# A change to a kernel

A Trainium2 kernel in raw Bass. Each change is traced through the code before it is run; then its result is given, and at the end why.

## The inputs

The reference program's inputs, by name, type and shape:

~~~text
x: float32 [8, 256, 256]
ctx_512: float32 [8, 120, 128]
L0_xattn_Wq: float32 [256, 256]
L0_xattn_bq: float32 [256]
L0_xattn_Wk: float32 [128, 256]
L0_xattn_bk: float32 [256]
L0_xattn_Wv: float32 [128, 256]
L0_xattn_bv: float32 [256]
L0_xattn_Wo: float32 [256, 256]
L0_xattn_bo: float32 [256]
L0_ffn_w_gate: float32 [1024, 256]
L0_ffn_w_up: float32 [1024, 256]
L0_ffn_w_down: float32 [256, 1024]
L1_xattn_ln1_g: float32 [256]
L1_xattn_ln1_b: float32 [256]
L1_xattn_ln2_g: float32 [256]
L1_xattn_ln2_b: float32 [256]
L1_xattn_a1_wq: float32 [16, 256, 32]
L1_xattn_a1_wk: float32 [16, 256, 32]
L1_xattn_a1_wv: float32 [16, 256, 32]
L1_xattn_a1_li1_w: float32 [512, 256]
L1_xattn_a1_li1_b: float32 [256]
L1_xattn_a1_lnx_g: float32 [256]
L1_xattn_a1_lnx_b: float32 [256]
L1_xattn_a1_lny_g: float32 [256]
L1_xattn_a1_lny_b: float32 [256]
L1_xattn_a1_ln3_g: float32 [256]
L1_xattn_a1_ln3_b: float32 [256]
L1_xattn_a1_li2_w: float32 [256, 1024]
L1_xattn_a1_li2_b: float32 [1024]
L1_xattn_a1_li3_w: float32 [1024, 256]
L1_xattn_a1_li3_b: float32 [256]
L1_xattn_a2_wq: float32 [16, 256, 32]
L1_xattn_a2_wk: float32 [16, 128, 32]
L1_xattn_a2_wv: float32 [16, 128, 32]
L1_xattn_a2_li1_w: float32 [512, 256]
L1_xattn_a2_li1_b: float32 [256]
L1_xattn_a2_lnx_g: float32 [256]
L1_xattn_a2_lnx_b: float32 [256]
L1_xattn_a2_lny_g: float32 [128]
L1_xattn_a2_lny_b: float32 [128]
L1_xattn_a2_ln3_g: float32 [256]
L1_xattn_a2_ln3_b: float32 [256]
L1_xattn_a2_li2_w: float32 [256, 1024]
L1_xattn_a2_li2_b: float32 [1024]
L1_xattn_a2_li3_w: float32 [1024, 256]
L1_xattn_a2_li3_b: float32 [256]
L1_ffn_W1: float32 [8, 256, 1024]
L1_ffn_W2: float32 [8, 1024, 256]
L1_ffn_Wg: float32 [256, 8]
L1_ffn_bg: float32 [8]
~~~

## The kernel

This version passes the check below. Parts that the changes do not touch are left out, as marked.

~~~python
from contextlib import ExitStack
import concourse.bass as bass
from concourse import mybir
F32 = mybir.dt.float32
BF16 = mybir.dt.bfloat16
F32R = mybir.dt.float32r
I32 = mybir.dt.int32
ALU = mybir.AluOpType
ACT = mybir.ActivationFunctionType
AX = mybir.AxisListType
P = 128
B, S, D = 8, 256, 256
C2, KV = 128, 120
HEADS = 16
D0, D1 = D // HEADS, 32
HD = HEADS * D1
INNER = 1024
E = 8
T = S // P
KC = D // P
HC = INNER // P
TILES = B * T
TOKENS = B * S
NP = B // 2
PT_TILES = 2 * T
PS = 2 * S
PS_KV = 2 * KV
EPS = 1e-5
UNIT = 2 * P
UNITS = TOKENS // UNIT + E - 1
BLOCKS = UNITS * T
# ... lines 32 to 37 stand in the diff
    ctx = ExitStack()
    with ctx:
# ... lines 40 to 42 left out
        x5_all = nc.dram_tensor("x5_rows", [TOKENS, D], F32).ap()
        x_rows = ins["x"].rearrange("b s n -> (b s) n")
# ... lines 45 to 48 left out
        onesf = sb("onesf", [P, P])
# ... lines 50 to 54 left out
        onehot = sb("onehot", [P, TILES, E], BF16)
# ... lines 56 to 65 left out
        maxT = layer("maxT", [P, S], F32R)
        max_rows = layer("max_rows", [P, T, P])
        half_ones = layer("half_ones", [P, 2, 32])
        mean_w = layer("mean_w", [P, 3]); scale_w = layer("scale_w", [P, 3]); asum = layer("asum", [P, 3])
# ... lines 70 to 82 left out
        BC = ["L0_xattn_bv", "L0_xattn_bo", "L1_xattn_ln1_g", "L1_xattn_ln1_b", "L1_xattn_ln2_g", "L1_xattn_ln2_b",
              "L1_xattn_a1_li1_b", "L1_xattn_a1_li3_b", "L1_xattn_a2_li1_b", "L1_xattn_a2_li3_b"]
        bvec = layer("bvec", [P, len(BC), D])
# ... lines 86 to 118 left out
        raw = [view(y_all[:].rearrange("p t n -> p (t n)"), 0, [2048]), view(y_all[:].rearrange("p t n -> p (t n)"), 2048, [2048]),
               view(r_k, 3840, [2048])]
        tern = [view(r_q, 4096 + 1024 * k, [2048], BF16) for k in range(3)]
        wgT, wuT = view(r_k, 6144, [KC, INNER], BF16), view(r_k, 7168, [KC, INNER], BF16)
        wdT = view(r_v, 7168, [HC, D], BF16)
        PT = view(r_a, 0, [4, 2 * S])
        PM = view(r_a, 2048, [4, 2, P])
        MX = max_rows[:]
        OS = [view(r_a, 3328 + 1024 * k, [2, 2 * S]) for k in range(2)]
        TS = view(r_a, 5376, [2 * S])
        RT = [view(r_a, at, [2 * S]) for at in (5888, 2048)]
        XHB = view(r_a, 0, [PT_TILES, D])
        N1 = view(r_a, 1024, [PT_TILES, D], BF16)
        N1T = view(r_a, 1536, [KC, PS], BF16)
        SG = view(r_a, 2048, [2, 512])
        HH = [view(r_a, 3072 + 1024 * k, [INNER]) for k in range(2)]
        N2 = [view(r_a, 5120 + 512 * k, [INNER], BF16) for k in range(2)]
        N2T = [view(r_a, 6144 + 512 * k, [HC, P], BF16) for k in range(2)]
        XHC = [view(r_a, at, [PT_TILES, D]) for at in (7168, 0)]
# ... lines 138 to 142 left out
        XB = [view(r_a, 1024 * k, [PT_TILES, D]) for k in range(2)]
        XH3 = view(r_a, 2048, [PT_TILES, D])
        XHQ = view(r_a, 3072, [PT_TILES, D])
# ... lines 146 to 152 left out
        wq0, wk0, wv0 = view(r_w, 0, [KC, D]), view(r_w, 512, [D]), view(r_w, 768, [D])
        wo0 = view(r_w, 1024, [KC, D])
        W1 = {"wq": view(r_w, 1536, [KC, HD]), "wk": view(r_w, 2560, [KC, HD]), "wv": view(r_w, 3584, [KC, HD])}
        W2 = {"wq": view(r_a, 8384, [KC, HD]), "wk": view(r_a, 9408, [1, HD]), "wv": view(r_a, 9920, [1, HD])}
# ... lines 157 to 165 stand in the diff
        def sa(at, n, rows=P):
            return small[0:rows, at:at + n]
# ... lines 168 to 174 stand in the diff
                 "dve_chain", "pool_chain", "var_ready", "rstd_ready",
                 "ctxT_done", "ctxT_ready", "kv0_done", "km_ready", "vm_ready", "xh_ready", "xT_done", "ft_ready", "q0_done", "q0_ready",
                 "wsum_ready", "wtot_done", "wtot_used", "scaled", "rounded", "tern_ready", "ternT_done", "ternT_ready",
                 "s_done", "max_ready", "maxT_done", "maxT_ready", "z_done", "exp_done", "pm_ready", "pv_done", "os_ready", "rt_ready", "oT_ready",
                 "xbo_ready", "wo_done", "wo_used", "n1_ready", "n1T_done", "n1T_ready", "gu_done", "silu_done", "hh_done",
                 "hq_ready", "n2_ready", "n2T_done", "n2T_ready", "dn0_done", "x3_ready",
                 "c_xh_ready", "c_xT_done", "c_ftx_ready", "c_fty_ready", "c_done", "c_ready", "y_li1_ready",
                 "li1_done", "xb_ready", "yb_ready", "xh3_ready", "x3T_done", "ft3_ready", "xhq_ready", "xqT_done", "ftq_ready",
                 "r_done", "r_ready", "dn_done", "y_ready", "cxh_ready", "cyT_done", "cyT_ready", "d_lid_ready",
                 "x5_ready", "logits_done", "lg_ready", "x_pre_ready"]
        sem = {n: layer_sems.enter_context(nc.semaphore(n)) for n in NAMES}
        UNIT_OF = {}
        for a in ("L0", "a1", "a2"):
            per = COUNT[a] // B
            for i in range(COUNT[a]):
                UNIT_OF[FIRST[a] + i] = (a, i // per, i % per)
        def queries(n, j, x, t=None):
# ... lines 192 to 194 left out
            at = (b % 2) * S
            return q[:, m, at:at + S] if t is None else q[:, m, at + t * P:at + (t + 1) * P]
        def keys(n, j, x=None):
# ... lines 198 to 201 left out
            if a == "a1":
                k = KT[b // 2][32 * j:32 * j + 32]
                at = (b % 2) * S
                return k[:, m, at:at + S] if x is None else k[:, m, at + (1 - x) * P:at + (2 - x) * P]
# ... lines 206 to 213 left out
        def attended_rows(n):
            a, b, m = UNIT_OF[n]
            q = slice((b % 2) * S, (b % 2 + 1) * S)
# ... lines 217 to 219 left out
            return (QT0 if a == "L0" else QT)[b // 2][:, m, q], OS[n % 2][:, 0, 0:S], RT[n % 2][:, 0:S]
        def nkeys(n):
            return P if UNIT_OF[n][0] == "a1" else KV
        def column(n, x):
            return slice(S * x, S * (x + 1)) if n is None or UNIT_OF[n][0] == "a1" else slice(PS_KV * x, PS_KV * (x + 1))
        with nc.Block() as block:
            @block.sync
            def _(sp):
                def load(name, dst, src):
                    sp.dma_start(dst, src).then_inc(sem[name], 16)
                def chunked(n):
                    return ins[n].rearrange("(c p) n -> p c n", p=P)
                def heads(name, n, dst):
                    for c in range(ins[n].shape[1] // P):
                        load(name, dst[:, c, :].rearrange("p (h d) -> p h d", h=HEADS),
                             ins[n][:, c * P:(c + 1) * P, :].rearrange("h p d -> p h d"))
                def x_load(p):
                    load(f"x_loaded{p}", X[p], x_rows[PS * p:PS * (p + 1), :].rearrange("(t q) n -> q t n", q=P))
                load("ctx_loaded", CT[0:KV], ins["ctx_512"].rearrange("b k n -> k b n"))
                x_load(0)
                load("w0_loaded", wk0, ins["L0_xattn_Wk"])
                load("w0_loaded", wv0, ins["L0_xattn_Wv"])
                load("w0_loaded", wq0, chunked("L0_xattn_Wq"))
# ... lines 243 to 255 stand in the diff
                for n in ("wq", "wk", "wv"):
                    heads("a1_loaded", f"L1_xattn_a1_{n}", W1[n])
                sp.wait_ge(sem["c_done"], 12 * NP)
                for n in ("li1", "li2", "li3"):
                    load("li_a1_loaded", LI["a1"][n], chunked(f"L1_xattn_a1_{n}_w"))
                load("ctx2_loaded", CT2[0:KV], ins["ctx_512"].rearrange("b k n -> k b n"))
# ... lines 262 to 264 left out
                for n in ("li1", "li2", "li3"):
                    load("li_a2_loaded", LI["a2"][n], chunked(f"L1_xattn_a2_{n}_w"))
# ... lines 267 to 272 left out
            def _(pool):
# ... lines 274 to 279 left out
                def rstd(tiles=PT_TILES, twice=False):
# ... lines 281 to 283 left out
                    v = sa(at + 48, 2 * tiles).rearrange("p (t k) -> p t k", k=2)[:, :, 1]
                    ve = sa(at + 64, tiles)
                    pool.wait_ge(sem["var_ready"], norms)
                    if twice:
                        link(pool.tensor_tensor(ve, v, onepe[:, 0:tiles], ALU.mult))
# ... lines 289 to 291 left out
                    pool.tensor_tensor(sa(at + 72, tiles), ve, neghalf[:, 0:tiles], ALU.pow).then_inc(sem["rstd_ready"], 1)
                pool.memset(small[:], 0.0)
                pool.memset(epst[:], EPS)
                pool.memset(neghalf[:], -0.5)
                pool.memset(onepe[:], 1.0 + EPS)
                pool.memset(eps2[:], EPS * EPS)
                pool.memset(neg_magic[:], -MAGIC)
                for m in (ident, identb):
                    pool.memset(m[:], 0.0)
                for m in (strict, onesb, onesf, own16):
# ... lines 302 to 324 left out
                last.then_inc(sem["masks_ready"], 1)
                rstd()
# ... lines 327 to 333 stand in the diff
                    pool.tensor_tensor(dst, o, r, ALU.mult).then_inc(sem["oT_ready"], 1)
                for i in range(L0_UNITS):
                    scaled(i, i + 1)
# ... lines 337 to 345 left out
                def causal(n, h):
                    pool.wait_ge(sem["exp_done"], 2 * n + h + 1)
                    for x in range(2):
                        q0 = S * x + (1 - x) * P
# ... lines 350 to 353 left out
                def add_li1(t, a):
                    pool.tensor_tensor(y_all[:, t, :], y_all[:, t, :], bvec[:, BC.index(f"L1_xattn_{a}_li1_b"), :], ALU.add
                                       ).then_inc(sem["y_li1_ready"], 1)
                n0 = FIRST["a1"]
# ... lines 358 to 367 left out
                pool.wait_ge(sem["d_lid_ready"], 1)
# ... lines 369 to 376 left out
                for t in range(TILES):
# ... lines 378 to 380 left out
                    pool.wait_ge(sem["y_li1_ready"], TILES + t + 1)
# ... lines 382 to 393 left out
            def _(dve):
                chain = norms = 0
                def step(ins_):
                    nonlocal chain
                    ins_.then_inc(sem["dve_chain"], 1)
                    chain += 1
                    dve.wait_ge(sem["dve_chain"], chain)
# ... lines 401 to 413 left out
                def rstd_of(k, t, rows=P):
                    return sa(LN_W * (k % 4) + 72 + t, 1, rows)
                def apply(dst, src, k, rows=P, tiles=PT_TILES):
                    dve.wait_ge(sem["rstd_ready"], k + 1)
                    for t in range(tiles):
                        ins_ = dve.tensor_scalar(dst[0:rows, t, :], src[0:rows, t, :], mean_of(k, t, rows), rstd_of(k, t, rows),
                                                 ALU.subtract, ALU.mult)
                    return ins_
                def gained(tmp, dst, src, k, n):
                    g, b = (bvec[:, BC.index(f"L1_xattn_{n}_{e}"), :] for e in ("g", "b"))
                    dve.wait_ge(sem["var_ready"], k + 1)
                    for t in range(PT_TILES):
                        ins_ = dve.scalar_tensor_tensor(tmp[:, t, :], src[:, t, :], mean_of(k, t), g, ALU.subtract, ALU.mult)
                    step(ins_)
                    dve.wait_ge(sem["rstd_ready"], k + 1)
                    for t in range(PT_TILES):
                        ins_ = dve.scalar_tensor_tensor(dst[:, t, :], tmp[:, t, :], rstd_of(k, t), b, ALU.mult, ALU.add)
                    step(ins_)
                dve.wait_ge(sem["const_ready"], 1)
                dve.wait_ge(sem["x_loaded0"], 16)
# ... lines 434 to 437 left out
                for x in range(2):
                    ins_ = dve.tensor_scalar(sel[:, x, :], onesf[:], sel_col[:, x:x + 1], None, ALU.mult)
# ... lines 440 to 442 left out
                for m in range(KC):
                    ins_ = dve.tensor_tensor(bk_mask[:, 2 * m:2 * m + 2], par_mask[:], pv("L0_xattn_bk", m).to_broadcast([P, 2]),
                                             ALU.mult)
                ins_.then_inc(sem["bkm_ready"], 1)
                for p in range(NP):
# ... lines 448 to 450 left out
                    if p + 1 < NP:
                        dve.wait_ge(sem[f"x_loaded{p + 1}"], 16)
# ... lines 453 to 463 stand in the diff
                            VM[0:KV, 2 * p:2 * p + 2, :, par, par * D0:(par + 1) * D0],
                            ps[0:KV, 6, :].rearrange("p (b a k d) -> p b a k d", b=2, k=2, d=D0)[:, :, :, par, :],
                            bvec[0:KV, BC.index("L0_xattn_bv"), :].rearrange("p (o a k d) -> p o a k d", o=1, k=2, d=D0
# ... lines 467 to 478 stand in the diff
                    nm = sa(NMX, 8 * pp)
                    dve.wait_ge(sem["s_done"], 4 * n + 4)
                    src = bank(n % 2, 0, 4)
# ... lines 482 to 488 left out
                    dve.tensor_tensor(low, nm, high, ALU.subtract).then_inc(sem["max_ready"], 1)
                def normalise(n):
                    a, b, m = UNIT_OF[n]
                    w = 2 * S if a == "a2" else S
# ... lines 493 to 496 left out
                    rec = sa(RS, w // d)
                    step(dve.reciprocal(rec, TS[:, 0:w].rearrange("p (k d) -> p k d", d=d)[:, :, 0]))
                    if a == "a1":
                        step(dve.transpose(RT[0][:, 0:w], rec.rearrange("p (k o) -> p k o", o=1).to_broadcast([P, w // d, d])))
                        dst, o, _ = attended_rows(n)
                        dve.tensor_tensor(dst, o, RT[0][:, 0:w], ALU.mult).then_inc(sem["oT_ready"], 1)
                    else:
                        if n >= 2:
                            dve.wait_ge(sem["oT_ready"], n - 1)
                        dve.transpose(RT[n % 2][:, 0:w], rec.rearrange("p (k o) -> p k o", o=1).to_broadcast([P, w // d, d])
                                      ).then_inc(sem["rt_ready"], 1)
                def attention(a, between):
# ... lines 509 to 525 stand in the diff
                    step(dve.tensor_scalar(su, am, EPS, 1.0 / 127.0, ALU.max, ALU.mult))
                    step(dve.reciprocal(sc, su))
                def front_sum(p):
                    dve.wait_ge(sem["wo_done"], p + 1)
                    dve.wait_ge(sem["xbo_ready"], p + 1)
                    ins_ = dve.tensor_tensor(X[p].rearrange("p (k t) n -> p k (t n)", k=2), bank(1, 0, 2),
                                             X[p].rearrange("p (k t) n -> p k (t n)", k=2), ALU.add)
                    ins_.then_inc(sem["wo_used"], 1)
                    dve.wait_ge(sem["wo_used"], p + 1)
                    return stats(X[p])
# ... lines 536 to 543 stand in the diff
                    dve.tensor_scalar(N1, XHB, -MAGIC, 127.0, ALU.add, ALU.min).then_inc(sem["n1_ready"], 1)
                def gated(p, i):
                    g = PT_TILES * p + i
                    for j in range(2):
# ... lines 548 to 554 stand in the diff
                    dve.tensor_scalar(sa(SD + i, 1), sa(SU2, 1), mean_w[:, 2:3], None, ALU.mult)
                    dve.tensor_scalar(HH[g % 2], HH[g % 2], sa(SC2, 1), MAGIC, ALU.mult, ALU.add).then_inc(sem["hq_ready"], 1)
                def down_sum(p, i):
                    dve.wait_ge(sem["dn0_done"], PT_TILES * p + i + 1)
                    dve.scalar_tensor_tensor(X[p][:, i, :], bank(1, 2)[:, (i % 2) * D:(i % 2 + 1) * D], sa(SD + i, 1), X[p][:, i, :],
                                             ALU.mult, ALU.add).then_inc(sem["x3_ready"], 1)
                def project_inputs(p):
                    dve.wait_ge(sem["x3_ready"], PT_TILES * (p + 1))
                    k = stats(X[p])
                    if p >= 2:
                        dve.wait_ge(sem["c_xT_done"], p - 1)
                    gained(XHC[p % 2], Y[p], X[p], k, "ln1")
                    k = stats(Y[p])
                    apply(XHC[p % 2], Y[p], k).then_inc(sem["c_xh_ready"], 1)
                k = front_sum(0)
# ... lines 570 to 587 stand in the diff
                    dve.wait_ge(sem["li1_done"], at + i + 1)
                    dve.wait_ge(sem["y_li1_ready"], PT_TILES * (at + i + 1))
# ... lines 590 to 592 left out
                    ins_ = dve.tensor_tensor(XB[i % 2].rearrange(flat, k=2), bank(0, 0, 2), Y[i].rearrange(flat, k=2), ALU.add)
# ... lines 594 to 602 left out
                for i in range(NP + 1):
                    if i < NP:
                        normed_sum(i, 0)
                    if i >= 1:
# ... lines 607 to 610 left out
                        ins_ = dve.tensor_tensor(Y[p].rearrange(flat, k=2), bank(1, 2, 2), Y[p].rearrange(flat, k=2), ALU.add)
# ... lines 612 to 620 left out
                def choose(p):
                    dve.wait_ge(sem["logits_done"], p + 1)
                    lg, eq = (sa(at, PT_TILES * E).rearrange("p (t e) -> p t e", t=PT_TILES) for at in (LG, EQ))
                    mx, idx = (sa(at, PT_TILES).rearrange("p (t o) -> p t o", o=1).to_broadcast([P, PT_TILES, E]) for at in (LMX, IDX))
# ... lines 625 to 635 left out
                for i in range(NP + 2):
                    if i < NP:
                        normed_sum(i, NP)
                    if 1 <= i <= NP:
# ... lines 640 to 643 left out
                        ins_ = dve.tensor_tensor(X[p].rearrange(flat, k=2), bank(1, 2, 2), X[p].rearrange(flat, k=2), ALU.add)
# ... lines 645 to 653 left out
            def _(act):
                act.wait_ge(sem["pvT_done"], 1)
                act.activation(pvec[:], ps[:, 7, 0:ncol], ACT.Copy).then_inc(sem["pv_ready"], 1)
                for p in range(NP):
                    act.wait_ge(sem["ctxT_done"], p + 1)
                    act.activation(CTT[:, PS_KV * p:PS_KV * (p + 1)], ps[:, 4, 0:PS_KV], ACT.Copy).then_inc(sem["ctxT_ready"], 1)
                    act.wait_ge(sem["xT_done"], p + 1)
                    act.activation(FTA[p % 2], ps[:, 0:2, :], ACT.Copy).then_inc(sem["ft_ready"], 1)
# ... lines 662 to 664 left out
                    for m in range(2):
                        for par in range(2):
                            k = 2 * m + par
                            ins_ = act.activation(KM0[:, k, 2 * p:2 * p + 2, :],
                                                  ps[:, 5, PS_KV * m:PS_KV * (m + 1)].rearrange("p (b k) -> p b k", b=2),
                                                  ACT.Identity, bias=bk_mask[:, k:k + 1], scale=par_mask[:, par:par + 1])
                    ins_.then_inc(sem["km_ready"], 1)
                    act.wait_ge(sem["q0_done"], p + 1)
# ... lines 673 to 681 stand in the diff
                def exponentials(n):
                    nk = nkeys(n)
                    scale = float(D0) ** -0.5 if UNIT_OF[n][0] == "L0" else float(D1) ** -0.5
                    act.wait_ge(sem["z_done"], 4 * n + 4)
                    for x in range(2):
                        act.activation(PT[0:nk, 2 * x:2 * x + 2, :], bank(n % 2, 2 * x, 2)[0:nk], ACT.Exp, scale=scale
                                       ).then_inc(sem["exp_done"], 1)
                def out_copy(n):
                    w = 2 * S if UNIT_OF[n][0] == "a2" else S
# ... lines 691 to 693 left out
                    act.activation(OS[n % 2][:, :, 0:w], bank(n % 2, 0, 2)[:, :, 0:w], ACT.Copy).then_inc(sem["os_ready"], 1)
                def attention(a, between):
                    for i in range(COUNT[a] + 1):
                        if i < COUNT[a]:
                            max_copy(FIRST[a] + i)
                        if i >= 1:
                            out_copy(FIRST[a] + i - 1)
                        if i < COUNT[a]:
# ... lines 702 to 709 stand in the diff
                for k, dst in ((0, wgT), (1, wuT)):
                    act.wait_ge(sem["ternT_done"], k + 1)
                    for i in range(KC):
                        act.activation(dst[:, i, :], ps[:, 2 * k + i, :].bitcast(BF16), ACT.Copy).then_inc(sem["ternT_ready"], 1)
                act.wait_ge(sem["ternT_done"], 3)
                for c in range(KC):
                    act.activation(wdT[:, :, c * P:(c + 1) * P], ps[:, 6 + c, :].bitcast(BF16).rearrange("p (i o) -> p i o", i=HC),
# ... lines 717 to 723 stand in the diff
                    for j in range(2):
# ... lines 725 to 731 stand in the diff
                    act.activation(N2[g % 2], HH[g % 2], ACT.Identity, bias=neg_magic[:], scale=1.0).then_inc(sem["n2_ready"], 1)
                def whole_copy(p, i):
                    g = PT_TILES * p + i
                    act.wait_ge(sem["n2T_done"], g + 1)
                    if g >= 2:
                        act.wait_ge(sem["dn0_done"], g - 1)
# ... lines 738 to 745 stand in the diff
                    silu(p, 2)
                    whole(p, 1)
                    whole_copy(p, 1)
# ... lines 749 to 758 stand in the diff
                    return ins_
                def a1_inputs(p):
# ... lines 761 to 764 left out
                for p in range(NP):
                    for k in range(12):
# ... lines 767 to 770 left out
                        act.activation(dst, ps[:, 2 + (12 * p + k) % 6, :], ACT.Copy).then_inc(sem["c_ready"], 1)
# ... lines 772 to 778 left out
                def ff_inputs(p, at, a):
                    act.wait_ge(sem["x3T_done"], at + p + 1)
                    gained_copy(FT3, ps[:, 2:4, :], f"L1_xattn_{a}_ln3_g", f"L1_xattn_{a}_ln3_b").then_inc(sem["ft3_ready"], 1)
                def hidden(a):
                    for m in range(HC):
                        src = piece_ready()
                        act.activation(HT[:, m, :], src, ACT.Gelu, bias=pv(f"L1_xattn_{a}_li2_b", m), scale=1.0
                                       ).then_inc(sem["r_ready"], 1)
                for p in range(NP):
                    act.wait_ge(sem["cyT_done"], p + 1)
                    act.activation(CYT[:, PS_KV * p:PS_KV * (p + 1)], ps[:, 2 + p % 2, 0:PS_KV], ACT.Identity,
                                   bias=pv("L1_xattn_a2_lny_b", 0), scale=pv("L1_xattn_a2_lny_g", 0)).then_inc(sem["cyT_ready"], 1)
                for p in range(NP):
                    for h in range(2):
                        src = piece_ready()
                        act.activation(KT2[p][:, 2 * h:2 * h + 2, :, :],
                                       src[:, 0:2 * PS_KV].rearrange("p (m b k) -> p m b k", m=2, b=2), ACT.Copy
                                       ).then_inc(sem["r_ready"], 1)
                    for b in range(2):
                        src = piece_ready()
                        act.activation(V2[2 * p + b][0:KV, :], src[0:KV, :], ACT.Copy).then_inc(sem["r_ready"], 1)
                for i in range(1, NP + 2):
# ... lines 801 to 807 left out
                    if i >= 2:
                        for m in range(4):
                            src = piece_ready()
                            act.activation(QT[i - 2][:, m, :], src, ACT.Copy).then_inc(sem["r_ready"], 1)
                attention("a2", lambda i: None)
                for i in range(1, NP + 2):
                    if i <= NP:
                        ff_inputs(i - 1, NP, "a2")
                    if i >= 2:
                        act.wait_ge(sem["xqT_done"], NP + i - 1)
                        act.activation(FTQ, ps[:, 2:4, :], ACT.Copy).then_inc(sem["ftq_ready"], 1)
# ... lines 819 to 821 left out
            def _(pe):
# ... lines 823 to 828 left out
                def ctx_transposes(p):
                    if p == 0:
                        pe.wait_ge(sem["ctx_loaded"], 16)
# ... lines 832 to 836 left out
                def keys_values(p):
                    pe.wait_ge(sem["ctxT_ready"], p + 1)
                    if p == 0:
                        pe.wait_ge(sem["w0_loaded"], 16 * 3)
# ... lines 841 to 846 left out
                    for b in range(2):
                        ins_ = pe.matmul(ps[0:KV, 6, D * b:D * (b + 1)], c[:, KV * b:KV * (b + 1)], wv0, start=True, stop=True)
# ... lines 849 to 863 left out
                pe.wait_ge(sem["pv_loaded"], 16 * len(PP))
                pe.transpose(ps[:, 7, 0:ncol], pv_rows[0:ncol, :], ident[0:ncol, 0:ncol]).then_inc(sem["pvT_done"], 1)
                for p in range(NP):
                    ctx_transposes(p)
# ... lines 868 to 879 stand in the diff
                        pe.wait_ge(sem["os_ready"], n - 1)
                    for t in range(T):
                        for j in range(4):
                            o = bank(n % 2, j)
# ... lines 884 to 893 left out
                def max_transposes(n):
                    pe.wait_ge(sem["max_ready"], n + 1)
# ... lines 896 to 901 stand in the diff
                    pe.wait_ge(sem["maxT_ready"], n + 1)
                    for x in range(2):
                        for j in range(4):
                            pe.matmul(bank(n % 2, j)[0:nk, column(None, x)], keys(n, j, x), queries(n, j, x), start=True, stop=False,
                                      tile_position=(32 * j, 0))
                        for j in range(4):
                            ins_ = pe.matmul(bank(n % 2, j)[0:nk, column(None, x)], sel[32 * j:32 * j + 32, 0 if a == "a1" else x, 0:nk],
# ... lines 909 to 911 left out
                def weights_of(n, j, x):
                    return PT[0:nkeys(n), j, S * x:S * (x + 1)]
                def sums(n):
                    a = UNIT_OF[n][0]
                    for h in range(2):
                        pe.wait_ge(sem["exp_done"], 2 * n + h + 1)
                        for x in range(2):
                            ones = half_ones[0:KV, x, :] if a == "L0" else onesf[0:nkeys(n), 0:32]
                            at = S * x if a == "a2" else 0
                            for j in (2 * h, 2 * h + 1):
                                pe.matmul(bank(n % 2, 1)[32 * j:32 * j + 32, at:at + S], ones, weights_of(n, j, x),
                                          start=(a == "a2" or x == 0), stop=(a == "a2" or x == 1), tile_position=(0, 32 * j))
                def weighted(n):
                    a = UNIT_OF[n][0]
                    o = bank(n % 2, 0)
                    if a == "a1":
                        for x, q0, masked, start, stop in ((0, P, 1, True, True), (0, 0, 0, True, False), (1, 0, 1, False, True)):
                            if masked:
                                pe.wait_ge(sem["pm_ready"], 2 * (n - FIRST["a1"]) + 2)
# ... lines 931 to 934 left out
                    else:
                        for x in range(2):
                            at = S * x if a == "a2" else 0
                            for j in range(4):
                                ins_ = pe.matmul(o[32 * j:32 * j + 32, at:at + S], values(n, j, x), weights_of(n, j, x),
                                                 start=(a == "a2" or x == 0), stop=(a == "a2" or x == 1), tile_position=(0, 32 * j))
                    ins_.then_inc(sem["pv_done"], 1)
                def attention(a):
                    n0, n1 = FIRST[a], FIRST[a] + COUNT[a]
                    for n in range(n0, n1 + 1):
                        if n < n1:
# ... lines 946 to 950 left out
                        if n < n1:
# ... lines 952 to 954 left out
                        if n < n1:
                            shifted_scores(n)
                pe.wait_ge(sem["q0_ready"], NP)
# ... lines 958 to 964 stand in the diff
                    for t in range(PT_TILES):
                        for c in range(chunks):
                            ins_ = pe.matmul(o[:, t // 2, (t % 2) * D:(t % 2 + 1) * D], src[:, c, t * P:(t + 1) * P], w[:, c, :],
                                             start=(c == 0), stop=(c == chunks - 1))
                    return ins_
                def output(p):
                    if p >= 1:
                        pe.wait_ge(sem["wo_used"], p)
                    pe.wait_ge(sem["oT_ready"], 4 * p + 4)
# ... lines 974 to 982 stand in the diff
                    ins_.then_inc(sem["n1T_done"], 1)
                def gate_up(p, i):
                    g = PT_TILES * p + i
                    if i == 0:
                        pe.wait_ge(sem["n1T_ready"], p + 1)
                    for j in range(2):
                        if g >= 1:
                            pe.wait_ge(sem["hh_done"], 2 * g + j - 1)
                        for k, w in enumerate((wgT, wuT)):
                            for c in range(KC):
                                ins_ = pe.matmul(bank(0, 2 * j + k), N1T[:, c, i * P:(i + 1) * P], w[:, c, j * 512:(j + 1) * 512],
                                                 start=(c == 0), stop=(c == KC - 1))
                        ins_.then_inc(sem["gu_done"], 1)
# ... lines 996 to 1004 stand in the diff
                        ins_ = pe.transpose(o[:, c * P:(c + 1) * P], N2[g % 2][:, c * P:(c + 1) * P], identb[:])
                    ins_.then_inc(sem["n2T_done"], 1)
                def down(p, i):
                    g = PT_TILES * p + i
                    pe.wait_ge(sem["n2T_ready"], g + 1)
                    if g >= 1:
                        pe.wait_ge(sem["x3_ready"], g)
                    for c in range(HC):
                        ins_ = pe.matmul(bank(1, 2)[:, (i % 2) * D:(i % 2 + 1) * D], N2T[g % 2][:, c, :], wdT[:, c, :],
                                         start=(c == 0), stop=(c == HC - 1))
                    ins_.then_inc(sem["dn0_done"], 1)
# ... lines 1016 to 1018 left out
                for k in range(2):
                    pe.wait_ge(sem["tern_ready"], k + 1)
                    t_k = tern[k].rearrange("p (c i) -> p c i", i=D)
# ... lines 1022 to 1026 left out
                t_d = tern[2].rearrange("p (c i) -> p c i", i=INNER)
                for c in range(KC):
                    for i in range(HC):
                        ins_ = pe.transpose(ps[:, 6 + c, i * 64:(i + 1) * 64].bitcast(BF16), t_d[:, c, i * P:(i + 1) * P], identb[:])
# ... lines 1031 to 1039 stand in the diff
                    hidden_transposes(p, 1)
                    if p + 1 < NP:
                        output(p + 1)
                    gate_up(p, 3)
# ... lines 1044 to 1053 stand in the diff
                        pe.wait_ge(sem["hh_done"], 2 * TILES)
                    if p >= 1:
                        pe.wait_ge(sem["c_fty_ready"], p)
# ... lines 1057 to 1059 left out
                for p in range(NP):
                    for k in range(12):
                        n = 12 * p + k
                        o = ps[:, 2 + n % 6, :]
                        if k == 0:
                            pe.wait_ge(sem["c_ftx_ready"], p + 1)
                        if k == 4:
                            pe.wait_ge(sem["c_fty_ready"], p + 1)
                        if n >= 6:
                            pe.wait_ge(sem["c_ready"], n - 5)
                        if k == 8 and p + 1 < NP:
                            a1_transposes(p + 1)
                        m = k % 4
# ... lines 1073 to 1089 left out
                def attended(p, a):
# ... lines 1091 to 1094 left out
                    pe.wait_ge(sem["oT_ready"], FIRST[a] + per * (p + 1))
# ... lines 1096 to 1247 left out
        with nc.Block() as block:
# ... lines 1249 to 1253 left out
            def _(pe):
                oh = onehot[:].rearrange("p t e -> p (t e)")
                pe.matmul(ps[:, 0, 0:TILES * E], strict[:], oh, start=True, stop=True)
                pe.matmul(ps[:, 1, 0:TILES * E], onesb[:], oh, start=True, stop=True).then_inc(counts_done, 1)
# ... lines 1258 to 1265 left out
                def step(ins_):
                    ins_.then_inc(route_chain, 1)
                    n[0] += 1
                    dve.wait_ge(route_chain, n[0])
# ... lines 1270 to 1354 left out
        with nc.Block() as block:
# ... lines 1356 to 1421 left out
            def _(dve):
# ... lines 1423 to 1456 left out
                def result(n, k):
# ... lines 1458 to 1461 left out
                    dve.tensor_tensor(ZB[k][:], bank(k, 0, 2)[:, :, 0:D], XR[k][:, :, 0:D], ALU.add).then_inc(es["z_ready", k], 1)
# ... lines 1463 to 1480 left out
            def _(act):
# ... lines 1482 to 1487 left out
                def high1(n, k, c, first=False):
# ... lines 1489 to 1491 left out
                    act.activation(W1H[k][:, c, :], W1B[k][:, c, :], ACT.Copy).then_inc(es["hi_ready", k], 1)
                def high2(n, k, first=False):
# ... lines 1494 to 1496 left out
                    for c in (slice(0, HC // 2), slice(HC // 2, HC)):
                        act.activation(W2H[k][:, c, :], W2B[k][:, c, :], ACT.Copy).then_inc(es["hi_ready", k], 1)
                def keep_rows(n, k, first=False):
# ... lines 1500 to 1502 left out
                    act.activation(XR[k][:], RB[k][:], ACT.Copy).then_inc(es["rows_kept", k], 1)
# ... lines 1504 to 1523 left out
            def _(pe):
# ... lines 1525 to 1546 left out
                def down(n, k):
                    wait(pe, "lo2_ready", k, n + 1)
                    for c in range(HC):
                        if c in (0, 4, 6):
                            wait(pe, "h_split", k, n * 4 + (2 if c == 0 else c // 2 + 1))
                        for t in range(T):
                            ins_ = product(bank(k, t)[:, 0:D], [x[:, c, t * P:(t + 1) * P] for x in (HTH[k], HTL[k])],
                                           [w[k][:, c, :] for w in (W2H, W2L)], c == 0, c == HC - 1)
                    ins_.then_inc(es["e_y_done", k], 1)
# ... lines 1556 to 1562 left out
def kernel(**inputs):
# ... lines 1564 to 1568 left out
    arrays, ins = {}, {}
    for name, a in inputs.items():
        a = _np.ascontiguousarray(a)
        arrays[f"in_{name}"] = a
        ins[name] = nc.dram_tensor(f"in_{name}", a.shape, _mybir.dt.from_np(a.dtype), kind="ExternalInput").ap()
# ... lines 1574 to 1577 left out
~~~

## The check

Each version is built for the chip and then run in the instruction-level simulator with its race detector on. The run must end, and the outputs must be finite and agree with the reference within bounds. A version can fail by a data race, a semaphore race, a deadlock, NaN or inf, wrong values, a read of memory that it has not written, or a refusal by the build. The simulator fills memory that was never written with NaN and refuses most reads of bytes that still belong to an earlier tile. The race detector takes semaphore waits and drains, with what follows from them, as order. Queue order serves between TensorE's matmuls and transposes, except in the row-tile case below; on another engine it does not order a compute instruction's write after an earlier compute instruction's read, whatever the distance. It also counts as data races, when nothing orders them, two engines on one PSUM bank and 32-partition quadrant, reads included; two matmuls from different row tiles of one tiling mode into one bank and quadrant; and two Pool instructions in which different Q7 cores both read or both write the same 16 partitions, the cores being counted from each operand's start partition. A wait on an engine's compute instruction covers its earlier compute instructions. Most reads of SBUF or PSUM bytes last written under another tensor's name are refused, padding included.

## Change 1, to the kernel above

~~~diff
--- before.py
+++ after.py
@@ -32,6 +32,7 @@
 MAGIC = 1.5 * 2.0 ** 23
 PAD_ID = TOKENS
 L0_UNITS, A1_UNITS, A2_UNITS = 2 * B, 4 * B, 2 * B
+TOTAL_AT = 4
 FIRST = {"L0": 0, "a1": L0_UNITS, "a2": L0_UNITS + A1_UNITS}
 COUNT = {"L0": L0_UNITS, "a1": A1_UNITS, "a2": A2_UNITS}
 def build(nc, ins, out):
@@ -157,9 +158,9 @@
         LI = {"a1": dict(li1=view(r_w, 0, [4, D]), li2=view(r_w, 1024, [KC, INNER]), li3=view(r_w, 3072, [HC, D])),
               "a2": dict(li1=view(r_w, 0, [4, D]), li2=view(r_w, 1024, [KC, INNER]), li3=view(r_w, 3072, [HC, D]))}
         LN_W = 80
-        NMX, RS, AM, SC, SU, SGT, SUT, SD = 320, 336, 352, 356, 360, 364, 368, 372
-        AM2, SC2, SU2 = 376, 378, 380
+        NMX, RS, AM, SC, SU, SGT, SUT, SD = 320, 336, 352, 356, 360, 364, 372, 380
         LG, EQ, LMX, IDX = 384, 416, 448, 452
+        AM2, SC2, SU2 = 456, 458, 460
         ST, MV, VE, RSTD, SPARE = 96, 108, 112, 114, 120
         def sm(k, at, n):
             return small[:, 256 * k + at:256 * k + at + n]
@@ -168,7 +169,7 @@
         ps = ctx.enter_context(nc.psum_tensor("ps", [P, 8, 512], F32))
         def bank(h, b, n=1):
             return ps[:, 4 * h + b, :] if n == 1 else ps[:, 4 * h + b:4 * h + b + n, :]
-        NAMES = ["x_loaded0", "x_loaded1", "x_loaded2", "x_loaded3", "ctx_loaded", "w0_loaded", "pv_loaded", "bv_loaded",
+        NAMES = ["x_loaded0", "x_loaded1", "x_loaded2", "x_loaded3", "ctx_loaded", "w0_loaded", "pv_loaded", "bv0_loaded", "bv_loaded",
                  "q_loaded0", "q_loaded1", "q_loaded2", "wo_loaded", "moe_loaded", "a1_loaded", "li_a1_loaded", "a2_loaded",
                  "ctx2_loaded", "li_a2_loaded", "x5_stored",
                  "const_ready", "masks_ready", "sel_ready", "pvT_done", "pv_ready", "bkm_ready", "vm_zeroed",
@@ -243,13 +244,16 @@
                 for n in PP:
                     c0, m = col[n]
                     load("pv_loaded", pv_rows[c0:c0 + m, :], ins[n].rearrange("(c p) -> c p", p=P))
-                for k, n in enumerate(BC):
-                    load("bv_loaded", bvec[:, k, :], ins[n].rearrange("(a n) -> a n", a=1).to_broadcast([P, D]))
+                def rows(name, k):
+                    load(name, bvec[:, k, :], ins[BC[k]].rearrange("(a n) -> a n", a=1).to_broadcast([P, D]))
+                rows("bv0_loaded", 0)
                 for p in range(1, NP):
                     x_load(p)
                 load("q_loaded0", raw[0].rearrange("p (c i) -> p c i", i=D), chunked("L0_ffn_w_gate"))
                 load("q_loaded1", raw[1].rearrange("p (c i) -> p c i", i=D), chunked("L0_ffn_w_up"))
                 load("q_loaded2", raw[2].rearrange("p (c i) -> p c i", i=INNER), chunked("L0_ffn_w_down"))
+                for k in range(1, len(BC)):
+                    rows("bv_loaded", k)
                 load("wo_loaded", wo0, chunked("L0_xattn_Wo"))
                 load("moe_loaded", wg_moe[:], chunked("L1_ffn_Wg"))
                 load("moe_loaded", bgt[:], ins["L1_ffn_bg"].rearrange("(a n) -> a n", a=1).to_broadcast([P, E]))
@@ -327,7 +331,7 @@
                 pool.memset(view(r_q, 0, [4096]), 0.0).then_inc(sem["vm_zeroed"], 1)
                 for p in range(1, NP):
                     rstd()
-                pool.wait_ge(sem["bv_loaded"], 16 * len(BC))
+                pool.wait_ge(sem["bv_loaded"], 16 * (len(BC) - 1))
                 def scaled(n, count):
                     pool.wait_ge(sem["rt_ready"], count)
                     dst, o, r = attended_rows(n)
@@ -453,11 +457,7 @@
                         k0 = stats(X[p + 1])
                     if p == 0:
                         dve.wait_ge(sem["vm_zeroed"], 1)
-                        dve.wait_ge(sem["bv_loaded"], 16 * len(BC))
-                        for n1, n3 in (("a1_li1_b", "a1_li3_b"), ("a2_li1_b", "a2_li3_b")):
-                            n1, n3 = (bvec[:, BC.index("L1_xattn_" + n), :] for n in (n1, n3))
-                            ins_ = dve.tensor_tensor(n3, n3, n1, ALU.subtract)
-                        ins_.then_inc(sem["d_lid_ready"], 1)
+                        dve.wait_ge(sem["bv0_loaded"], 16)
                     dve.wait_ge(sem["kv0_done"], p + 1)
                     for par in range(2):
                         ins_ = dve.tensor_tensor(
@@ -467,12 +467,6 @@
                                                                              )[:, :, :, par, :].to_broadcast([KV, 2, 8, D0]),
                             ALU.add)
                     ins_.then_inc(sem["vm_ready"], 1)
-                for k in range(3):
-                    dve.wait_ge(sem["wtot_done"], k + 1)
-                    dve.tensor_scalar(mean_w[:, k:k + 1], ps[:, 7, 256 + k:257 + k], 1.0 / (INNER * D), EPS, ALU.mult, ALU.max
-                                      ).then_inc(sem["wtot_used"], 1)
-                    dve.wait_ge(sem["wtot_used"], k + 1)
-                    step(dve.reciprocal(scale_w[:, k:k + 1], mean_w[:, k:k + 1]))
                 def maxima(n):
                     nk = nkeys(n)
                     pp = 1 if nk == P else 2
@@ -509,17 +503,29 @@
                     for i in range(COUNT[a] + 1):
                         if i < COUNT[a]:
                             maxima(FIRST[a] + i)
+                        if FIRST[a] + i == TOTAL_AT:
+                            dve.wait_ge(sem["wtot_done"], 1)
+                            dve.tensor_scalar(mean_w[:], bank(TOTAL_AT % 2, 0)[:, S:S + 3], 1.0 / (INNER * D), EPS, ALU.mult, ALU.max
+                                              ).then_inc(sem["wtot_used"], 1)
+                            dve.wait_ge(sem["wtot_used"], 1)
+                            step(dve.reciprocal(scale_w[:], mean_w[:]))
                         if i >= 1:
                             normalise(FIRST[a] + i - 1)
                         between(i)
                 def rounding(i):
-                    if i in (2, 5, 8):
-                        k = i // 3
-                        dve.tensor_scalar(raw[k], raw[k], scale_w[:, k:k + 1], MAGIC, ALU.mult, ALU.add).then_inc(sem["scaled"], 1)
-                    if i in (3, 6, 9):
-                        k = i // 3 - 1
-                        dve.wait_ge(sem["scaled"], k + 1)
-                        dve.tensor_scalar(raw[k], raw[k], MAGIC + 1.0, MAGIC - 1.0, ALU.min, ALU.max).then_inc(sem["rounded"], 1)
+                    if i == 0:
+                        dve.wait_ge(sem["bv_loaded"], 16 * (len(BC) - 1))
+                        for n1, n3 in (("a1_li1_b", "a1_li3_b"), ("a2_li1_b", "a2_li3_b")):
+                            n1, n3 = (bvec[:, BC.index("L1_xattn_" + n), :] for n in (n1, n3))
+                            ins_ = dve.tensor_tensor(n3, n3, n1, ALU.subtract)
+                        ins_.then_inc(sem["d_lid_ready"], 1)
+                    if TOTAL_AT < i <= TOTAL_AT + 6:
+                        k = (i - TOTAL_AT - 1) // 2
+                        if (i - TOTAL_AT) % 2 == 1:
+                            dve.tensor_scalar(raw[k], raw[k], scale_w[:, k:k + 1], MAGIC, ALU.mult, ALU.add).then_inc(sem["scaled"], 1)
+                        else:
+                            dve.wait_ge(sem["scaled"], k + 1)
+                            dve.tensor_scalar(raw[k], raw[k], MAGIC + 1.0, MAGIC - 1.0, ALU.min, ALU.max).then_inc(sem["rounded"], 1)
                 attention("L0", rounding)
                 def quant_scales(src, am, su, sc):
                     step(dve.tensor_reduce(am, src, AX.X, ALU.max, apply_absolute_value=True))
@@ -536,8 +542,8 @@
                 def front_quant(p, k):
                     step(apply(XHB, X[p], k))
                     quant_scales(XHB, sa(AM, 4), sa(SU, 4), sa(SC, 4))
-                    dve.tensor_scalar(sa(SGT, 4), sa(SU, 4), mean_w[:, 0:1], None, ALU.mult)
-                    dve.tensor_scalar(sa(SUT, 4), sa(SU, 4), mean_w[:, 1:2], None, ALU.mult)
+                    dve.tensor_scalar(sa(SGT + 4 * (p % 2), 4), sa(SU, 4), mean_w[:, 0:1], None, ALU.mult)
+                    dve.tensor_scalar(sa(SUT + 4 * (p % 2), 4), sa(SU, 4), mean_w[:, 1:2], None, ALU.mult)
                     for t in range(PT_TILES):
                         ins_ = dve.tensor_scalar(XHB[:, t, :], XHB[:, t, :], sa(SC + t, 1), MAGIC, ALU.mult, ALU.add)
                     step(ins_)
@@ -548,7 +554,7 @@
                         dve.wait_ge(sem["silu_done"], 2 * g + j + 1)
                         if g >= 2 and j == 0:
                             dve.wait_ge(sem["n2_ready"], g - 1)
-                        dve.scalar_tensor_tensor(HH[g % 2][:, j * 512:(j + 1) * 512], bank(0, 2 * j + 1), sa(SUT + i, 1), SG[:, j, :],
+                        dve.scalar_tensor_tensor(HH[g % 2][:, j * 512:(j + 1) * 512], bank(0, 2 * j + 1), sa(SUT + 4 * (p % 2) + i, 1), SG[:, j, :],
                                                  ALU.mult, ALU.mult).then_inc(sem["hh_done"], 1)
                     dve.wait_ge(sem["hh_done"], 2 * g + 2)
                     quant_scales(HH[g % 2], sa(AM2, 1), sa(SU2, 1), sa(SC2, 1))
@@ -570,18 +576,22 @@
                 front_quant(0, k)
                 for p in range(NP):
                     gated(p, 0)
+                    if p >= 1:
+                        down_sum(p - 1, 3)
                     gated(p, 1)
                     down_sum(p, 0)
-                    gated(p, 2)
                     if p + 1 < NP:
                         k = front_sum(p + 1)
+                    else:
+                        project_inputs(0)
+                    gated(p, 2)
                     down_sum(p, 1)
+                    if p + 1 < NP:
+                        front_quant(p + 1, k)
                     gated(p, 3)
                     down_sum(p, 2)
-                    down_sum(p, 3)
-                    if p + 1 < NP:
-                        front_quant(p + 1, k)
-                for p in range(NP):
+                down_sum(NP - 1, 3)
+                for p in range(1, NP):
                     project_inputs(p)
                 attention("a1", lambda i: None)
                 def normed_sum(i, at):
@@ -673,9 +683,6 @@
                     for m in range(KC):
                         ins_ = act.activation(QT0[p][:, m, :], ps[:, 2 + m, :], ACT.Identity, bias=pv("L0_xattn_bq", m), scale=1.0)
                     ins_.then_inc(sem["q0_ready"], 1)
-                for k in range(3):
-                    act.wait_ge(sem[f"q_loaded{k}"], 16)
-                    act.activation(tern[k], raw[k], ACT.Abs, accum_out=asum[:, k:k + 1]).then_inc(sem["wsum_ready"], 1)
                 def max_copy(n):
                     act.wait_ge(sem["maxT_done"], n + 1)
                     act.activation(maxT[:], bank(n % 2, 0)[:, 0:S], ACT.Copy).then_inc(sem["maxT_ready"], 1)
@@ -702,8 +709,11 @@
                             exponentials(FIRST[a] + i)
                         between(i)
                 def ternary(i):
-                    if i in (4, 7, 10):
-                        k = (i - 1) // 3 - 1
+                    if i < 3:
+                        act.wait_ge(sem[f"q_loaded{i}"], 16)
+                        act.activation(tern[i], raw[i], ACT.Abs, accum_out=asum[:, i:i + 1]).then_inc(sem["wsum_ready"], 1)
+                    if TOTAL_AT + 3 <= i <= TOTAL_AT + 7 and (i - TOTAL_AT) % 2 == 1:
+                        k = (i - TOTAL_AT - 3) // 2
                         act.wait_ge(sem["rounded"], k + 1)
                         act.activation(tern[k], raw[k], ACT.Identity, bias=neg_magic[:], scale=1.0).then_inc(sem["tern_ready"], 1)
                 attention("L0", ternary)
@@ -717,7 +727,7 @@
                                    ACT.Copy).then_inc(sem["ternT_ready"], 1)
                 def input_copy(p):
                     act.wait_ge(sem["n1T_done"], p + 1)
-                    act.activation(N1T, ps[:, 7, :].bitcast(BF16).rearrange("p (c s) -> p c s", c=KC), ACT.Copy
+                    act.activation(N1T, ps[:, 4, :].bitcast(BF16).rearrange("p (c s) -> p c s", c=KC), ACT.Copy
                                    ).then_inc(sem["n1T_ready"], 1)
                 def silu(p, i):
                     g = PT_TILES * p + i
@@ -725,7 +735,7 @@
                         act.wait_ge(sem["gu_done"], 2 * g + j + 1)
                         if g >= 1:
                             act.wait_ge(sem["hh_done"], 2 * g + j - 1)
-                        act.activation(SG[:, j, :], bank(0, 2 * j), ACT.Silu, scale=sa(SGT + i, 1)).then_inc(sem["silu_done"], 1)
+                        act.activation(SG[:, j, :], bank(0, 2 * j), ACT.Silu, scale=sa(SGT + 4 * (p % 2) + i, 1)).then_inc(sem["silu_done"], 1)
                 def whole(p, i):
                     g = PT_TILES * p + i
                     act.wait_ge(sem["hq_ready"], g + 1)
@@ -738,8 +748,8 @@
                     act.activation(N2T[g % 2], ps[:, 7, :].bitcast(BF16).rearrange("p (c s) -> p c s", c=HC), ACT.Copy
                                    ).then_inc(sem["n2T_ready"], 1)
                 input_copy(0)
+                silu(0, 0)
                 for p in range(NP):
-                    silu(p, 0)
                     silu(p, 1)
                     whole(p, 0)
                     whole_copy(p, 0)
@@ -749,10 +759,11 @@
                     silu(p, 3)
                     whole(p, 2)
                     whole_copy(p, 2)
+                    if p + 1 < NP:
+                        input_copy(p + 1)
+                        silu(p + 1, 0)
                     whole(p, 3)
                     whole_copy(p, 3)
-                    if p + 1 < NP:
-                        input_copy(p + 1)
                 def gained_copy(dst, src, g, b):
                     for m in range(KC):
                         ins_ = act.activation(dst[:, m, :], src[:, m, :], ACT.Identity, bias=pv(b, m), scale=pv(g, m))
@@ -868,12 +879,6 @@
                     x_transposes(p)
                     keys_values(p)
                     first_queries(p)
-                for k in range(3):
-                    pe.wait_ge(sem["wsum_ready"], k + 1)
-                    if k >= 1:
-                        pe.wait_ge(sem["wtot_used"], k)
-                    pe.matmul(ps[:, 7, 256 + k:257 + k], onesf[:], asum[:, k:k + 1], start=True, stop=True
-                              ).then_inc(sem["wtot_done"], 1)
                 def scores(n):
                     a, b, m = UNIT_OF[n]
                     if n >= 2:
@@ -896,6 +901,11 @@
                     for t in range(T):
                         ins_ = pe.transpose(bank(n % 2, 0)[:, t * P:(t + 1) * P], MX[:, t, :], ident[:])
                     ins_.then_inc(sem["maxT_done"], 1)
+                    if n == TOTAL_AT:
+                        pe.wait_ge(sem["wsum_ready"], 3)
+                        pe.wait_ge(sem["maxT_ready"], n + 1)
+                        pe.matmul(bank(n % 2, 0)[:, S:S + 3], onesf[:], asum[:], start=True, stop=True).then_inc(sem["wtot_done"], 1)
+                        pe.wait_ge(sem["wtot_used"], 1)
                 def shifted_scores(n):
                     a, b, m = UNIT_OF[n]
                     nk = nkeys(n)
@@ -958,7 +968,6 @@
                 pe.wait_ge(sem["km_ready"], NP)
                 pe.wait_ge(sem["vm_ready"], NP)
                 pe.wait_ge(sem["pv_ready"], 1)
-                pe.wait_ge(sem["wtot_used"], 3)
                 pe.wait_ge(sem["sel_ready"], 1)
                 attention("L0")
                 def project_rows(o, src, w, chunks):
@@ -974,9 +983,7 @@
                     project_rows(bank(1, 0, 2), QT0[p], wo0, KC).then_inc(sem["wo_done"], 1)
                 def input_transposes(p):
                     pe.wait_ge(sem["n1_ready"], p + 1)
-                    if p >= 1:
-                        pe.wait_ge(sem["n2T_ready"], PT_TILES * p)
-                    o = ps[:, 7, :].bitcast(BF16)
+                    o = ps[:, 4, :].bitcast(BF16)
                     for m in range(KC):
                         for t in range(PT_TILES):
                             ins_ = pe.transpose(o[:, m * PS + t * P:m * PS + (t + 1) * P], N1[:, t, m * P:(m + 1) * P], identb[:])
@@ -996,9 +1003,7 @@
                 def hidden_transposes(p, i):
                     g = PT_TILES * p + i
                     pe.wait_ge(sem["n2_ready"], g + 1)
-                    if i == 0:
-                        pe.wait_ge(sem["n1T_ready"], p + 1)
-                    if i >= 1:
+                    if g >= 1:
                         pe.wait_ge(sem["n2T_ready"], g)
                     o = ps[:, 7, :].bitcast(BF16)
                     for c in range(HC):
@@ -1031,9 +1036,11 @@
                 ins_.then_inc(sem["ternT_done"], 1)
                 pe.wait_ge(sem["ternT_ready"], 6)
                 input_transposes(0)
+                gate_up(0, 0)
                 for p in range(NP):
-                    gate_up(p, 0)
                     gate_up(p, 1)
+                    if p >= 1:
+                        down(p - 1, 3)
                     hidden_transposes(p, 0)
                     gate_up(p, 2)
                     down(p, 0)
@@ -1044,10 +1051,11 @@
                     down(p, 1)
                     hidden_transposes(p, 2)
                     down(p, 2)
-                    hidden_transposes(p, 3)
-                    down(p, 3)
                     if p + 1 < NP:
                         input_transposes(p + 1)
+                        gate_up(p + 1, 0)
+                    hidden_transposes(p, 3)
+                down(NP - 1, 3)
                 def a1_transposes(p):
                     pe.wait_ge(sem["c_xh_ready"], p + 1)
                     if p == 0:
~~~

### Trace

1. Hunks in order.
 - New constant `TOTAL_AT = 4`.
 - `small` columns: SGT 364-371, SUT 372-379, SD 380-383, AM2/SC2/SU2 at 456/458/460.
 - New semaphore `bv0_loaded`; bvec row 0 loads alone, rows 1 to 9 later on `bv_loaded`.
 - Pool waits for 144 instead of 160.
 - DVE: li differences and mean/reciprocal move into L0 attention; rounding is retimed; SGT/SUT alternate by `p % 2`; FFN order changes, with `project_inputs(0)` inside p=3.
 - ACT: Abs sums move to i=0..2, ternary to i=7, 9, 11; `N1T` is copied from bank 4; `silu(p+1, 0)` runs early.
 - PE: one totals matmul at n=4; start waits reduced; `input_transposes` writes bank 4; `gate_up(p+1, 0)` runs early; `down(p, 3)` runs late.

2. bvec. `rows("bv0_loaded", 0)` gives 16, and DVE waits for 16 before reading row 0. Nine further loads give 9*16=144, awaited by Pool and by `rounding(0)`. Both are full counts. `ins_.then_inc(sem["d_lid_ready"], 1)` on the second subtract covers the first. No printed SP wait lies between these loads, so `rounding(0)` is not held.

3. Small columns. SD ends at 384, where LG begins; IDX covers 452-455 and AM2 begins at 456. Nothing named overlaps. The width of `small` is declared in left-out lines, so the reach to 460 cannot be checked.

4. Totals. ACT does Abs k at i=0, 1, 2 after `q_loaded{i}`. At n=4 PE waits `wsum_ready` 3 and `maxT_ready` 5. Does that wait lock? ACT at i=4 begins with `max_copy(4)`, which needs only `maxT_done` 5, just incremented. The matmul writes bank(0,0) columns 256 to 258 after ACT's read, and the score maxima were read before `max_ready` 5. DVE takes the totals straight after `maxima(4)`, then increments `wtot_used`; PE waits for 1 before shifted scores. Three columns from `asum` [128,3] match `mean_w` [128,3]. This closes, the bank-collision rule included.

5. Removed PE wait `wtot_used` 3: did it protect bank 7? Its old reader was the totals themselves, and pvec's read is covered by `pv_ready`. The other setup banks have `q0_ready`, `km_ready` and `vm_ready`. Closed.

6. Rounding: i=5,7,9 scale k=0,1,2; i=6,8,10 clamp after `scaled` 1,2,3. ACT at 7,9,11 gives k=0,1,2 and waits `rounded` 1,2,3. Abs's write of tern[k] precedes Identity's write through wsum, wtot and rounded. COUNT is 16, so every index occurs.

7. Bank 4. `front_sum(p)` reads banks 4 and 5 and precedes `n1_ready` p+1 on DVE with completed steps; PE waits for that before `input_transposes(p)`. ACT's copy raises `n1T_ready`, and `gate_up(p, 0)` waits for it before `output(p+1)` writes bank 4. Closed. `N1T` is rewritten for p+1 only after `n1T_done`, which comes after `gate_up(p, 3)` in PE order.

8. Is there a lock in the FFN? Take p=1.
 - PE: gate_up(1,1), down(0,3), hidden(1,0), gate_up(1,2), down(1,0), hidden(1,1), output(2), gate_up(1,3), down(1,1), hidden(1,2), down(1,2), transposes(2), gate_up(2,0), hidden(1,3).
 - gate_up(1,1) needs hh_done 10, from DVE's gated(1,0), whose silu ran already.
 - down(0,3) needs n2T_ready 4, which ACT gives after silu(1,0); hidden(0,3) has been issued.
 - DVE then does down_sum(0,3), giving x3_ready 4 for down(1,0).
 - front_sum(2) needs wo_done 3, and output(2) precedes gate_up(1,3), so gated(1,2) is reachable.
 - transposes(2) needs n1_ready 3, given before gated(1,3); gate_up(2,0) needs hh_done 15 and 16 from gated(1,3), whose silu comes from gate_up(1,3), already issued.
 No cycle appears in the printed order.

9. Scalars. `front_quant(p+1)` writes the other SGT/SUT half, whose last readers were page p-1; DVE has already waited for all their silus. SD+3 is read by `down_sum(p-1, 3)` and rewritten only in `gated(p, 3)`, after several `step` waits. HH is guarded by `n2_ready`, SG by `hh_done`, N2T by `dn0_done`. Closed.

10. `project_inputs(0)` at p=3: x3_ready 4 came long before. XHC[0] is at r_a 7168-8191, beyond N2T's end at 7168. Statistics keep their old order: four fronts, then the projections. Pool's matching rstd calls are partly in left-out lines; their calling order need not change.

11. What did its old place order? Formerly `c_xh_ready` 1 followed every `down_sum`. Now DVE raises it before gated(3,2), and `down_sum(NP - 1, 3)` comes after the loop. That instruction reads `bank(1, 2)`, which is bank 6, columns 256-511, after `dn0_done` 16, and raises `x3_ready` to 16.
 PE after `down(NP - 1, 3)` enters `a1_transposes(0)`: `c_xh_ready` 1 is already met, and `hh_done` 2*16=32 comes from gated(3,3), before the last two down_sums. down(3,3) itself waited `x3_ready` 15, covering only down_sum(3,2).

12. When does PE next write bank 6? The projection loop has `o = ps[:, 2 + n % 6, :]`: n=0..3 use banks 2..5, and n=4 uses bank 6. Its printed waits are `c_ftx_ready` 1 at k=0 and `c_fty_ready` 1 at k=4; `c_ready` starts at n=6. Both ft semaphores come from ACT's copies of PE transposes, and ACT's final FFN waits (`hq_ready` 16, `n2T_done` 16, `dn0_done` 14) do not include the last down_sum. Could `c_xh_ready` 2 help? It is awaited in `a1_transposes(1)` at k=8, too late.

13. Thus DVE's read of bank 6 and PE's n=4 write have no printed order. Even if DVE finishes earlier in time, there is no semaphore path. The Trainium skill's PSUM page requires guarding by bank and quadrant, so the read and write conflict on all four quadrants. Lines 1057-1059 and the start of `a1_inputs` are left out; no printed line there waits for `x3_ready` 16.

14. Weighing: totals, rounding, FFN order and bank 4 close. The lost order of `down_sum(3, 3)` before the first projection into bank 6 holds on every schedule for a detector that follows semaphore order. The forecast is a data race on PSUM bank 6, DVE read against PE write; a hidden wait is the main way to be wrong.

Verdict before the run: it fails with a data race (chance of passing: 13 in 100).

### Result

The version failed with a data race.

~~~text
PsumBankConflict: PSUM bank conflict (core 0): PE WRITE(ps) and the earlier DVE READ(ps) both use PSUM bank 6, partitions 0-31, and nothing orders them: the earlier instruction is DVE instruction #417 and engine PE is only synchronized with DVE instructions through #416.
Prior Instruction I-1482 : DVE TensorScalarPtr wait:S[dn0_done]>=16 out=[dt.float32@x_all_set+3840:[[4096, 128], [1, 256]]] in=[dt.float32@ps_set+3328:[[4096, 128], [1, 256]], dt.float32@small_set+383:[[512, 128], [1, 1]], dt.float32@x_all_set+3840:[[4096, 128], [1, 256]]] op0=AluOpType.mult reverse0=False op1=AluOpType.add reverse1=False apply_transpose=False is_tensor_scalar_addr=False is_scalar_tensor_tensor=True is_tensor_tensor_scan=False negate_second_output=False  update:S[x3_ready]++1
Current Instruction I-5335 :  PE Matmult wait:S[c_fty_ready]>=1 out=[dt.float32@ps_set+3072:[[4096, 128], [1, 512]]] in=[dt.float32@r_a_set+9216:[[10432, 128], [1, 512]], dt.float32@r_w_set+2560:[[5120, 128], [1, 128]]] start_tensor_calc=True stop_tensor_calc=False tile_size=(128, 128) tile_position=(0, 0) 
~~~

## Trying a fix

Steps 11 to 13 found this. The DVE read at ps+3328 with small+383 (SD+3) and `dn0_done` 16 is `down_sum(NP - 1, 3)`, instruction #417; the PE write at ps+3072 waiting `c_fty_ready` 1 is projection n=4. A wait for `x3_ready` 16 must precede it.

~~~diff
--- before.py
+++ after.py
@@ -1073,4 +1073,5 @@
                             pe.wait_ge(sem["c_ftx_ready"], p + 1)
                         if k == 4:
+                            pe.wait_ge(sem["x3_ready"], TILES)
                             pe.wait_ge(sem["c_fty_ready"], p + 1)
                         if n >= 6:
~~~

`TILES` is 16, and the sixteenth `x3_ready` increment is the last down_sum's own, so bank 6 is read before n=4 writes it. It needs only `dn0_done` 16, which PE has already issued, so no lock arises. For later pages the wait is already met. The remaining risk is another order that `c_xh_ready` 1 used to supply in left-out lines of the projections, hidden until now; the printed neighbours look covered by `hh_done` 32. Chance of passing: 86 in 100.

The patched version passed the check.

The pass confirms that a wait for `x3_ready` 16 before n=4 closes the race in the simulator; the patched version was not run on a chip. The patch cures the fault and gives up only the overlap of the last `down_sum` with PE work from n=4 on. The last `down_sum` needs `dn0_done` 16, and DVE reaches that instruction after `gated(3, 3)`, which waits for `silu_done` 32. No later PE work feeds either wait.

## Why change 1 failed

The deciding rule is that two engines on one PSUM bank and quadrant need order; the check and the Trainium skill's PSUM page agree. Before the change, `c_xh_ready` 1 followed every `down_sum` on DVE, so PE's wait for it in `a1_transposes(0)` covered the last read of the bank.

On a chip, overlapping accesses would raise a collision. PE must first go through transposes, ACT copies and four projections, so an actual overlap is unsettled (not run).

The trace in hindsight. The forecast of the trace was right. Steps 11 to 13 decided it, and they hold.

Step 13 rested on left-out lines, 1057-1059 and the start of `a1_inputs`; the result settles that nothing there supplies the order. Step 3 left open whether `small` reaches column 460; the message's row step of 512 settles it. Step 10 left Pool's rstd calls partly unseen. The patched version passed, so the closings on totals, rounding, bank 4 and the FFN order hold in the simulator. The trace named no second fault, and the passing run showed none.

To carry over. When software pipelining moves a PSUM read behind a signal that used to follow it, list the later accesses to that bank and quadrant by other engines, reads included, and check that each is still ordered after the moved read. Here the lost order was that of the first write to the bank after the loop, by a projection that rotates through banks.
